# A change to a kernel

A Trainium2 kernel in raw Bass. Each change is traced through the code before it is run; then its result is given, and at the end why.

## The inputs

From the reference program:

~~~python
kernel_name = 'mk_seq_postln_d2_jaxref_r8_5e0c7b'
~~~

The reference program's inputs, by name, type and shape:

~~~text
L0_attn_x: float32 [4, 512, 256]
L0_attn_q_kernel: float32 [256, 256]
L0_attn_k_kernel: float32 [256, 64]
L0_attn_v_kernel: float32 [256, 64]
L0_attn_out_kernel: float32 [256, 256]
L0_ffn_w_gating: float32 [2, 256, 1024]
L0_ffn_w_linear: float32 [1024, 256]
L1_attn_Wq: float32 [256, 1024]
L1_attn_Wk: float32 [256, 1024]
L1_attn_Wv: float32 [256, 2048]
L1_attn_Wg: float32 [256, 2048]
L1_attn_Ws: float32 [256, 1024]
L1_attn_Wo: float32 [2048, 256]
L1_attn_g_norm_weight: float32 [128]
L1_ffn_SU_ug: float32 [256]
L1_ffn_SU_dp: float32 [1024]
L1_ffn_Wscale_ug: float32 [2048]
L1_ffn_Wscale_dp: float32 [256]
L1_ffn_W_up: float32 [1024, 256]
L1_ffn_W_gate: float32 [1024, 256]
L1_ffn_W_down: float32 [256, 1024]
~~~

## The kernel

This version passes the check below. Parts that the changes do not touch are left out, as marked.

~~~python
import numpy as np
import concourse.bass as bass
from concourse import mybir
from contextlib import ExitStack
BATCH, T, C = 4, 512, 256
TOK = 128
NCH = T // TOK
KT = C // 128
HEADS, KV, HD = 16, 4, 16
QK = C + KV * HD
QKV = C + 2 * KV * HD
FF = 1024
FT = FF // 128
H1, DK, DV = 16, 64, 128
PAIRS = H1 // 2
QKS, VG = 3 * 128, 4 * 128
LN_EPS, RMS_EPS, GNORM_EPS = 1e-5, 1e-6, 1e-5
CLAMP = 32.0
W_SCALE = 256.0
def build_program(nc, a, out):
    f32, f16, bf16, f8 = mybir.dt.float32, mybir.dt.float16, mybir.dt.bfloat16, mybir.dt.float8e4
    i32, u16 = mybir.dt.int32, mybir.dt.uint16
    MAGIC = 1.5 * 2.0 ** 20
    MAGIC_B16 = 1.5 * 2.0 ** 4
    ALU, ACT, AX = mybir.AluOpType, mybir.ActivationFunctionType, mybir.AxisListType
    ctx = ExitStack()
    with ctx:
        def sb(name, shape, dt=f32):
            return ctx.enter_context(nc.sbuf_tensor(name + "_sb", shape, dt))
        def sem(name):
            return ctx.enter_context(nc.semaphore(name))
# ... lines 32 to 39 left out
        w_out1 = sb("w_out1", [128, H1, C])
# ... lines 41 to 48 left out
        A_WORDS, B_WORDS = 16384, 25650
        region_a = sb("region_a", [128, A_WORDS])
        region_b = sb("region_b", [128, B_WORDS])
        at = [0]
        def view(words, pattern=None, **kw):
            v = region_b[:, at[0]:at[0] + words]
            at[0] += words
            assert at[0] <= B_WORDS
            return v.rearrange(pattern, **kw) if pattern else v
# ... lines 58 to 93 left out
        x_b16 = view(NCH * C // 2).bitcast(bf16).rearrange("p (c n) -> p c n", c=NCH)
        xt_b16 = view(KT * T // 2).bitcast(bf16).rearrange("p (k t) -> p k t", k=KT)
        gate_b16 = view(T).bitcast(bf16).rearrange("p (s t) -> p s t", s=2)
        gelu_g = view(T).bitcast(bf16).rearrange("p (s t) -> p s t", s=2)
        up_b16 = view(T).bitcast(bf16).rearrange("p (s t) -> p s t", s=2)
        hid = view(FT * T // 2).bitcast(bf16)
        hid_magic = view(T).bitcast(bf16)
        hid_sum = view(T).bitcast(bf16)
        hid_r = view(BATCH * FT * T // 2).bitcast(bf16)
        W_PART = KT * PAIRS * (QKS + VG) // BATCH
        w_hi, w_lo = (region_a[:, n * 2 * W_PART:(n + 1) * 2 * W_PART].bitcast(f16) for n in range(2))
        w1_raw = w_out1[:, :, :].rearrange("p h n -> p (h n)")[:, 0:W_PART]
        at[0] = 0
        ot = view(H1 * T, "p (h t) -> p h t", h=H1)
        spare = KT * PAIRS * (QKS + VG)
        xt_hi, xt_lo = (region_a[:, spare + n * T:spare + (n + 1) * T].bitcast(f16).rearrange("p (k t) -> p k t", k=KT)
                        for n in range(2))
        og = region_a[:, spare + KT * T:A_WORDS].rearrange("p (c h d) -> p c h d", c=NCH, h=2)
        qz, kt_, et, v1, gs = [], [], [], [], []
        for _ in range(2):
            qz.append(view(2 * T, "p (h t) -> p h t", h=2))
# ... lines 115 to 140 left out
        def view_a(words, k=None):
            v = region_a[:, at_a[0]:at_a[0] + words]
            at_a[0] += words
            return v.rearrange("p (k n) -> p k n", k=k) if k else v
# ... lines 145 to 153 left out
        ps = ctx.enter_context(nc.psum_tensor("ps", [128, 8, 512], f32))
        names = """consts_loaded w0_loaded ident_cast
            xt0_loaded qkv_done ssq_done var_done rstd_done v_copied qn_done ropeparts_done rope_done
            hi_done copies_done lo_done q4t_placed kz_placed q4t_copied kzt_copied pads_done kz_zeroed
            v_staged scores_done exp_done probs_free enc_copied enc_turned rden_done enc_done
            ff0_loaded w_magic_ready w_sum_ready w_raw_used enc_staged enc0_turned enc0_t_ready out0_done
            res_ready bn_ready moments_ready ln_var_ready ln_rstd_ready ln_ready
            x_magic_ready x_sum_ready x_b16_ready xb_turned xt_b16_ready gate0_done up0_done gate0_rounded up0_rounded gelu_ready hid_ready
            exp2_ready magic_ready hid_sum_ready hid_r_ready down0_done
            w1_loaded w1_scaled w1_hi_ready w1_split wo_loaded gnorm_folded xs_staged x_turned xt_ready xt_lo_ready
            q_done k_done s_done vg_done q_ready k_ready s_clipped e_ready vg_read gate_ready
            a_done a_masked k_turned e_turned ktok_ready etok_ready csum_ready cinv_ready
            dv_done dk_done statek_ready statev_ready ok_done okn_ready ok_turned top_ready shifted_ready
            pv_ready total_ready pv_turned pc_ready b_done b_masked o_done ssq1_ready total2_ready var1_ready
            gain_ready og_ready og_turned ot_ready wo_done
            w2_loaded wu_done wu_scaled wd_done wd_stage x4_staged x4_turned xt4_ready gate1_done up1_done silu_ready
            hid1_ready down1_done out_stored""".split()
        S = {n: sem(n) for n in names}
        (consts_loaded, w0_loaded, ident_cast, xt0_loaded, qkv_done, ssq_done, var_done, rstd_done, v_copied,
         qn_done, ropeparts_done, rope_done, hi_done, copies_done, lo_done, q4t_placed, kz_placed, q4t_copied,
         kzt_copied, pads_done, kz_zeroed, v_staged, scores_done, exp_done, probs_free, enc_copied,
         enc_turned, rden_done, enc_done, ff0_loaded, w_magic_ready, w_sum_ready, w_raw_used, enc_staged,
         enc0_turned, enc0_t_ready, out0_done, res_ready, bn_ready, moments_ready, ln_var_ready,
         ln_rstd_ready, ln_ready, x_magic_ready, x_sum_ready, x_b16_ready, xb_turned, xt_b16_ready,
         gate0_done, up0_done, gate0_rounded, up0_rounded, gelu_ready, hid_ready, exp2_ready, magic_ready,
         hid_sum_ready, hid_r_ready, down0_done, w1_loaded, w1_scaled, w1_hi_ready, w1_split, wo_loaded,
         gnorm_folded, xs_staged, x_turned, xt_ready, xt_lo_ready, q_done, k_done, s_done, vg_done, q_ready,
         k_ready, s_clipped, e_ready, vg_read, gate_ready, a_done, a_masked, k_turned, e_turned, ktok_ready,
         etok_ready, csum_ready, cinv_ready, dv_done, dk_done, statek_ready, statev_ready, ok_done, okn_ready,
         ok_turned, top_ready, shifted_ready, pv_ready, total_ready, pv_turned, pc_ready, b_done, b_masked,
         o_done, ssq1_ready, total2_ready, var1_ready, gain_ready, og_ready, og_turned, ot_ready, wo_done,
         w2_loaded, wu_done, wu_scaled, wd_done, wd_stage, x4_staged, x4_turned, xt4_ready, gate1_done,
         up1_done, silu_ready, hid1_ready, down1_done, out_stored) = [S[n] for n in names]
        UNITS = BATCH * KV
        PAIRSTEPS = 2 * NCH
        PRIMED = (qkv_done, enc0_turned, x_turned, s_done, lo_done, copies_done, kz_placed, hid_ready,
                  gate_ready, hid1_ready, rstd_done, hi_done, enc_turned, ln_ready, e_ready,
                  cinv_ready, pc_ready, total2_ready, var1_ready, kzt_copied, q4t_copied, enc_copied,
                  enc_done, xt_b16_ready, res_ready, up0_rounded, b_masked, ot_ready, og_ready)
        def primed(count):
            return count + 1
        TAIL, FRONT = 0, 1
        def ln_power(pool, n, s=TAIL):
            pool.wait_ge(ln_var_ready, n + 1)
            nc.gpsimd.tensor_tensor(ln_rstd[:, s], ln_var[:, s], half[:, 0:NCH], ALU.pow).then_inc(ln_rstd_ready, 1)
        def layer_norm_steps(dve, n, dst, s=TAIL):
            def statistics():
                dve.wait_ge(res_ready, primed(n + 1))
                for c in range(NCH):
                    last = nc.vector.bn_stats(bn[:, s, c, :], res[s][:, c, :])
                last.then_inc(bn_ready, 1)
            def variance():
                dve.wait_ge(bn_ready, n + 1)
                nc.vector.memset(wait_carrier[:, :], 0.0)
                for c in range(NCH):
                    last = nc.vector.bn_aggr(moments[:, s, c, :], bn[:, s, c, :])
                last.then_inc(moments_ready, 1)
                dve.wait_ge(moments_ready, n + 1)
                nc.vector.tensor_scalar(ln_var[:, s].unsqueeze(2), moments[:, s, :, 1:2], LN_EPS, None,
                                        ALU.add).then_inc(ln_var_ready, 1)
            def normalise():
                dve.wait_ge(ln_rstd_ready, n + 1)
                for c in range(NCH):
                    last = nc.vector.tensor_scalar(dst[:, c, :], res[s][:, c, :], moments[:, s, c, 0:1], ln_rstd[:, s, c:c + 1],
                                                   ALU.subtract, ALU.mult)
                last.then_inc(ln_ready, 1)
            return [statistics, variance, normalise]
        def layer_norm(dve, n, dst):
            for step in layer_norm_steps(dve, n, dst):
                step()
        def batch_of(tile, b):
            return tile[:, b] if isinstance(b, int) else tile[:, bass.ds(b, 1)].rearrange("p a c n -> p (a c) n")
        block = ctx.enter_context(nc.Block())
        @block.sync
        def _(sp):
# ... lines 229 to 237 left out
            for n in range(3):
                if n:
                    sp.wait_ge(w_raw_used, 2 * n)
                sp.dma_start(w_raw, a["w_ff0"][n]).then_inc(ff0_loaded, 16)
            def stage_enc(b):
                sp.wait_ge(enc0_turned, primed(b))
                for k in range(KV):
                    sp.dma_start(enc_now[:, :, k * 64:(k + 1) * 64],
                                 enc_all[:, bass.ds(b * KV + k, 1)].rearrange("p k c n -> p (k c) n")).then_inc(enc_staged, 16)
            sp.wait_ge(enc_done, primed(UNITS))
            for b in range(BATCH):
                stage_enc(b)
                if b:
                    sp.wait_ge(w1_split, b)
                sp.dma_start(w1_raw, a["w_all"][b]).then_inc(w1_loaded, 16)
            sp.wait_ge(w1_split, BATCH)
            sp.dma_start(w_out1[:, :, :], a["w_out1"]).then_inc(wo_loaded, 16)
            sp.dma_start(gnorm[:, :], a["gnorm"]).then_inc(wo_loaded, 16)
            sp.wait_ge(ln_ready, primed(2 * BATCH))
            with sp.Fori(0, BATCH) as b:
                sp.wait_ge(x_turned, primed(b))
                sp.dma_start(xs[:, :, :].rearrange("p c n -> p (c n)"),
                             x[:, bass.ds(b, 1)].rearrange("p a c n -> p (a c n)")).then_inc(xs_staged, 16)
            sp.wait_ge(vg_done, BATCH * PAIRS * NCH)
            for dst, src in ((wu_raw, a["w_ug"]), (wd_raw, a["w_down"]), (su_ug, a["su_ug"]), (su_dp, a["su_dp"]),
                             (ws_ug, a["ws_ug"]), (ws_dp, a["ws_dp"])):
                sp.dma_start(dst, src).then_inc(w2_loaded, 16)
            def stage_x4(b):
                sp.dma_start(xs[:, :, :].rearrange("p c n -> p (c n)"),
                             x[:, bass.ds(b, 1)].rearrange("p a c n -> p (a c n)")).then_inc(x4_staged, 16)
            def store(b):
                sp.wait_ge(ln_ready, primed(3 * BATCH + b + 1))
                sp.dma_start(out[:, bass.ds(b, 1)], x[:, bass.ds(b, 1)]).then_inc(out_stored, 16)
            sp.wait_ge(x_turned, primed(BATCH))
            sp.wait_ge(ln_ready, primed(2 * BATCH + 1))
            stage_x4(0)
            sp.wait_ge(ln_ready, primed(3 * BATCH))
            with sp.Fori(0, BATCH - 1) as b:
                sp.wait_ge(x4_turned, b + 1)
                stage_x4(b + 1)
                store(b)
            store(BATCH - 1)
            sp.wait_ge(out_stored, 16 * BATCH)
        @block.gpsimd
        def _(pool):
# ... lines 283 to 287 left out
            nc.gpsimd.memset(v_all[:, :, :, :, 17:32], 0.0)
            nc.gpsimd.memset(kz, 0.0).then_inc(pads_done, 1)
            pool.wait_ge(pads_done, 1)
            nc.gpsimd.memset(v_now, 0.0).then_inc(probs_free, 2)
            pool.wait_ge(probs_free, 2)
            with pool.Fori(0, BATCH) as b:
                pool.wait_ge(var_done, b + 1)
                nc.gpsimd.tensor_tensor(rstd0, var0, half[:, :].rearrange("p (k c) -> p k c", k=2),
                                        ALU.pow).then_inc(rstd_done, 1)
            v_flat = v_all.rearrange("p b k c d -> p (b k) c d")
            with pool.Fori(0, UNITS) as u:
                pool.wait_ge(v_copied, BATCH)
                pool.wait_ge(probs_free, u * NCH + 2)
                nc.gpsimd.tensor_tensor(v_now, v_flat[:, bass.ds(u, 1)].rearrange("p a c d -> p (a c) d"),
                                        zeros[:, :].rearrange("p (c d) -> p c d", c=NCH), ALU.add).then_inc(v_staged, 1)
            def round_x(b):
                pool.wait_ge(x_magic_ready, 2 * b + 2)
                nc.gpsimd.tensor_tensor(x_sum, batch_of(x, b).rearrange("p c n -> p (c n)"), x_magic, ALU.add).then_inc(x_sum_ready, 1)
                pool.wait_ge(x_sum_ready, b + 1)
                nc.gpsimd.tensor_tensor(x_b16.rearrange("p c n -> p (c n)"), x_sum, x_magic,
                                        ALU.subtract).then_inc(x_b16_ready, 1)
            def split_low(b):
                pool.wait_ge(w1_hi_ready, b + 1)
                hi, lo = ((w[:, b * W_PART:(b + 1) * W_PART] if isinstance(b, int) else w[:, bass.ds(b * W_PART, W_PART)])
                          for w in (w_hi, w_lo))
                nc.gpsimd.tensor_tensor(lo, w1_raw, hi, ALU.subtract).then_inc(w1_split, 1)
            ln_power(pool, 0, FRONT)
            round_x(0)
            ln_power(pool, 1, FRONT)
            round_x(1)
            split_low(0)
            with pool.Fori(1, BATCH - 1) as b:
                ln_power(pool, b * 2, FRONT)
                ln_power(pool, b * 2 + 1)
                round_x(b + 1)
# ... lines 323 to 325 left out
            ln_power(pool, 2 * BATCH - 1)
            pool.wait_ge(wo_loaded, 2 * 16)
            nc.gpsimd.tensor_scalar(w_out1[:, :, :], w_out1[:, :, :], gnorm[:, :], 0.5 / W_SCALE, ALU.mult,
                                    ALU.mult).then_inc(gnorm_folded, 1)
            pool.wait_ge(ln_ready, primed(2 * BATCH))
            nc.gpsimd.memset(qz[0], 0.0)
            nc.gpsimd.memset(qz[1], 0.0)
            nc.gpsimd.memset(pcz, 0.0).then_inc(pads_done, 1)
            with pool.Fori(0, BATCH) as b:
                def gain_power(it):
                    pool.wait_ge(var1_ready, primed(it + 1))
                    nc.gpsimd.tensor_tensor(gain, var1, half[:, :], ALU.pow).then_inc(gain_ready, 1)
                with pool.Fori(0, PAIRS) as p:
                    gain_power(b * PAIRS + p)
# ... lines 340 to 343 left out
        def _(act):
            act.wait_ge(pads_done, 1)
            def act_squares(b):
                for c in range(NCH):
                    act.wait_ge(qkv_done, primed(b * NCH + (c + 1)))
                    nc.scalar.activation(squares[:, c, 0:C], ps[:, c, 0:C], ACT.Square, accum_out=ssq0[:, 0, c:c + 1])
                    last = nc.scalar.activation(squares[:, c, C:QK], ps[:, c, C:QK], ACT.Square,
                                                accum_out=ssq0[:, 1, c:c + 1])
                    last.then_inc(ssq_done, 1)
                last = nc.scalar.copy(v_all[:, bass.ds(b, 1), :, :, 0:16].rearrange("p a k c d -> p c (a k) d"),
                                      ps[:, 0:4, QK:QKV].rearrange("p c (k d) -> p c k d", d=HD))
                last.then_inc(v_copied, 1)
            def act_high_parts(b):
                act.wait_ge(rope_done, b + 1)
                act.wait_ge(kz_placed, primed(b * NCH))
                qv = rope_a[:, :, 0:C].rearrange("p c (h d) -> p c h d", d=HD)
                kv = rope_a[:, :, C:QK].rearrange("p c (k d) -> p c k d", d=HD)
                nc.scalar.copy(q4[:, :, :, 0, :], qv)
                nc.scalar.copy(kz[:, :, :, 0, :], kv).then_inc(hi_done, 1)
                nc.scalar.copy(q4[:, :, :, 1, :], qv)
                for z in (2, 12, 14):
                    last = nc.scalar.copy(kz[:, :, :, z, :], kv)
                last.then_inc(copies_done, 1)
                for c in range(NCH):
                    act.wait_ge(q4t_placed, b * NCH + (c + 1))
                    q4t_b = q4t[:, bass.ds(b, 1)]
                    nc.scalar.copy(q4t_b[:, :, :, c * TOK:(c + 1) * TOK].rearrange("p a h t -> p (a h) t"),
                                   ps[:, 4 + c, :].bitcast(f16).rearrange("p (h t) -> p h t", h=8)).then_inc(q4t_copied, 1)
            act_squares(0)
            with act.Fori(0, BATCH - 1) as b:
                act_squares(b + 1)
                act_high_parts(b)
            act_high_parts(BATCH - 1)
            with act.Fori(0, UNITS) as u:
                for k in range(PAIRSTEPS):
                    act.wait_ge(scores_done, u * PAIRSTEPS + (k + 1))
                    act.wait_ge(probs_free, u * NCH + (k // 2 + 1))
                    nc.scalar.activation(probs[:, k % 4], ps[:, 2 * (k % 2):2 * (k % 2) + 2, :], ACT.Exp).then_inc(exp_done, 1)
            def act_enc_t(b):
                act.wait_ge(enc0_turned, primed(b + 1))
                nc.scalar.copy(enc_t, ps[:, 0:2, :]).then_inc(enc0_t_ready, 1)
            def act_xt_b16(b):
                act.wait_ge(xb_turned, b + 1)
                nc.scalar.copy(xt_b16.rearrange("p k t -> p (k t)"), ps[:, 0, :].bitcast(bf16)).then_inc(xt_b16_ready, 1)
            def act_ffn0(b, more=True):
                for m in range(FT):
                    act.wait_ge(gate0_done, b * FT + (m + 1))
                    act.wait_ge(hid_ready, primed(b * FT + max(m - 1, 0)))
                    nc.scalar.copy(gate_b16[:, m % 2], ps[:, 4 + 2 * (m % 2), :]).then_inc(gate0_rounded, 1)
                    act.wait_ge(up0_done, b * FT + (m + 1))
                    nc.scalar.copy(up_b16[:, m % 2], ps[:, 5 + 2 * (m % 2), :]).then_inc(up0_rounded, 1)
                    act.wait_ge(gate0_rounded, b * FT + (m + 1))
                    nc.scalar.activation(gelu_g[:, m % 2], gate_b16[:, m % 2], ACT.Gelu_apprx_tanh).then_inc(gelu_ready, 1)
                    if m == 1 and more:
                        act_enc_t(b + 1)
                    if m == 3:
                        act.wait_ge(w1_loaded, b * 16 + 16)
                        nc.scalar.activation(w1_raw, w1_raw, ACT.Copy, scale=W_SCALE).then_inc(w1_scaled, 1)
                    if m == 5:
                        act.wait_ge(w1_scaled, b + 1)
                        nc.scalar.copy(w_hi[:, b * W_PART:(b + 1) * W_PART] if isinstance(b, int)
                                       else w_hi[:, bass.ds(b * W_PART, W_PART)], w1_raw).then_inc(w1_hi_ready, 1)
                if more:
                    act_xt_b16(b + 1)
            act_enc_t(0)
            act_xt_b16(0)
            with act.Fori(0, BATCH - 1) as b:
                act_ffn0(b)
            act_ffn0(BATCH - 1, more=False)
            act.wait_ge(pads_done, 2)
            def act_turn_x(b):
                act.wait_ge(x_turned, primed(b + 1))
                nc.scalar.copy(xt_hi, ps[:, 0:2, :]).then_inc(xt_ready, 1)
            def act_project_steps(it, j):
                def queries():
                    act.wait_ge(q_done, it + 1)
                    nc.scalar.activation(qz[j][0:64, 0, :], ps[0:64, 0, :], ACT.Copy, scale=DK ** -0.5 / W_SCALE)
                    nc.scalar.activation(qz[j][64:128, 1, :], ps[64:128, 0, :], ACT.Copy,
                                         scale=DK ** -0.5 / W_SCALE).then_inc(q_ready, 1)
                def gates():
                    act.wait_ge(s_clipped, it + 1)
                    nc.scalar.activation(et[j], clipped, ACT.Exp, scale=1 / W_SCALE).then_inc(e_ready, 1)
                def values(c):
                    def f():
                        act.wait_ge(vg_done, it * NCH + (c + 1))
                        act.wait_ge(gate_ready, primed(it * NCH + max(c - 1, 0)))
                        nc.scalar.activation(v1[j][:, c, :], ps[:, c % 2, 0:256], ACT.Copy, scale=1 / W_SCALE)
                        nc.scalar.activation(tanh_g[:, c % 2], ps[:, c % 2, 256:512], ACT.Tanh,
                                             scale=0.5 / W_SCALE).then_inc(vg_read, 1)
                    return f
                return [queries, gates] + [values(c) for c in range(NCH)]
            def act_keep_o(it, p):
                act.wait_ge(og_turned, it + 1)
                for h in range(2):
                    last = nc.scalar.copy(ot[:, bass.ds(p * 2 + h, 1), :], ps[:, 1 + 4 * h:2 + 4 * h, :])
                last.then_inc(ot_ready, 1)
            def act_pair(it, p, nxt, before, turn_x=None):
                act.wait_ge(k_turned, it + 1)
                nc.scalar.copy(ktok.rearrange("p c n -> p (c n)"), ps[:, 4, 0:3 * 128]).then_inc(ktok_ready, 1)
                if turn_x:
                    turn_x()
# ... lines 445 to 479 left out
            def act_xt4(b):
                act.wait_ge(x4_turned, b + 1)
                nc.scalar.copy(xt4, ps[:, 0:2, :]).then_inc(xt4_ready, 1)
            def act_ffn1(b, more=True):
                for m in range(FT):
                    act.wait_ge(gate1_done, b * FT + (m + 1))
                    act.wait_ge(hid1_ready, primed(b * FT + max(m - 1, 0)))
                    nc.scalar.activation(silu_g[:, m % 2], ps[:, 4 + 2 * (m % 2), :], ACT.Silu,
                                         scale=ws_ug[:, FT + m:FT + m + 1]).then_inc(silu_ready, 1)
                if more:
                    act_xt4(b + 1)
# ... lines 491 to 495 left out
        def _(dve):
# ... lines 497 to 504 left out
            def variance0(b):
                dve.wait_ge(ssq_done, b * NCH + NCH)
                dve.wait_ge(rstd_done, primed(b))
                nc.vector.tensor_scalar(var0[:, 0], ssq0[:, 0], 16.0 / C, 16.0 * RMS_EPS, ALU.mult, ALU.add)
                nc.vector.tensor_scalar(var0[:, 1], ssq0[:, 1], 1.0 / 64, RMS_EPS, ALU.mult,
                                        ALU.add).then_inc(var_done, 1)
            def norm_and_rotate(b):
                dve.wait_ge(rstd_done, primed(b + 1))
                dve.wait_ge(v_copied, b + 1)
                nc.vector.tensor_tensor(qkn[:, :, 0:C], ps[:, 0:4, 0:C],
                                        rstd0[:, 0].unsqueeze(2).to_broadcast([128, NCH, C]), ALU.mult)
                nc.vector.tensor_tensor(qkn[:, :, C:QK], ps[:, 0:4, C:QK],
                                        rstd0[:, 1].unsqueeze(2).to_broadcast([128, NCH, 64]),
                                        ALU.mult).then_inc(qn_done, 1)
                dve.wait_ge(qn_done, b + 1)
                dve.wait_ge(lo_done, primed(b))
                dve.wait_ge(copies_done, primed(b))
                nc.vector.tensor_tensor(ra_h, qkn_h, cos_t.unsqueeze(2).to_broadcast([128, NCH, QK // HD, HD]), ALU.mult)
                nc.vector.tensor_tensor(rb_h[:, :, :, 0:hs], qkn_h[:, :, :, hs:HD],
                                        sin_t[:, :, 0:hs].unsqueeze(2).to_broadcast([128, NCH, QK // HD, hs]), ALU.mult)
                nc.vector.tensor_tensor(rb_h[:, :, :, hs:HD], qkn_h[:, :, :, 0:hs],
                                        sin_t[:, :, hs:HD].unsqueeze(2).to_broadcast([128, NCH, QK // HD, hs]),
                                        ALU.mult).then_inc(ropeparts_done, 1)
                dve.wait_ge(ropeparts_done, b + 1)
                nc.vector.tensor_tensor(rope_a, rope_a, rope_b, ALU.add).then_inc(rope_done, 1)
            def low_parts(b):
                dve.wait_ge(hi_done, primed(b + 1))
                qv = rope_a[:, :, 0:C].rearrange("p c (h d) -> p c h d", d=HD)
                kv = rope_a[:, :, C:QK].rearrange("p c (k d) -> p c k d", d=HD)
                for z in (2, 3):
                    nc.vector.tensor_tensor(q4[:, :, :, z, :], qv, q4[:, :, :, 0, :], ALU.subtract)
                for z in (1, 3, 13, 15):
                    last = nc.vector.tensor_tensor(kz[:, :, :, z, :], kv, kz[:, :, :, 0, :], ALU.subtract)
                last.then_inc(lo_done, 1)
            def keep_keys(b):
                for c in range(NCH):
                    dve.wait_ge(kz_placed, primed(b * NCH + (c + 1)))
                    kzt_b = kzt[:, bass.ds(b, 1)]
                    nc.vector.tensor_copy(kzt_b[:, :, :, :, c * TOK:(c + 1) * TOK].rearrange("p a k z t -> p (a k z) t"),
                                          ps[:, 4 + c, :].bitcast(f16).rearrange("p (h t) -> p h t", h=8)).then_inc(kzt_copied, 1)
            variance0(0)
            norm_and_rotate(0)
            variance0(1)
            low_parts(0)
            with dve.Fori(1, BATCH - 1) as b:
                norm_and_rotate(b)
                keep_keys(b - 1)
                variance0(b + 1)
                low_parts(b)
            norm_and_rotate(BATCH - 1)
            keep_keys(BATCH - 2)
            low_parts(BATCH - 1)
            keep_keys(BATCH - 1)
            def round_weights(n):
                dst = (w_ff0[:, 0, :], w_ff0[:, 1, :], w_lin0.rearrange("p k n -> p (k n)"))[n // 2]
                w = slice((n % 2) * 1024, (n % 2 + 1) * 1024)
                dve.wait_ge(ff0_loaded, 16 * (n // 2) + 16)
                if n:
# ... lines 563 to 569 left out
                dve.wait_ge(w_sum_ready, n + 1)
                nc.vector.tensor_tensor(dst[:, w], w_sum, w_magic, ALU.subtract).then_inc(w_raw_used, 1)
            def dve_unit(u):
                dve.wait_ge(probs_free, u * NCH + (NCH + 2))
# ... lines 574 to 592 left out
                def residual():
                    dve.wait_ge(out0_done, b + 1)
                    dve.wait_ge(ln_ready, primed(norms))
                    nc.vector.tensor_tensor(res[FRONT], x_b, ps[:, 0:2, :].rearrange("p s (c n) -> p (s c) n", c=2),
                                            ALU.add).then_inc(res_ready, 1)
                def power_of_two():
                    dve.wait_ge(ln_ready, primed(n + 1))
                    nc.vector.tensor_scalar(x_magic.bitcast(i32), x_flat.bitcast(i32), 0x7F800000, None,
                                            ALU.bitwise_and).then_inc(x_magic_ready, 1)
                def magic_number():
                    dve.wait_ge(x_magic_ready, magic + 1)
                    nc.vector.tensor_scalar(x_magic, x_magic, 2.0 ** -6, MAGIC, ALU.max, ALU.mult).then_inc(x_magic_ready, 1)
                return [residual] + layer_norm_steps(dve, n, x_b, FRONT) + [power_of_two, magic_number]
            def tail_steps(b, n, norms):
                def residual():
                    dve.wait_ge(down0_done, b + 1)
                    dve.wait_ge(ln_ready, primed(norms))
                    nc.vector.tensor_tensor(res[TAIL], batch_of(x, b), ps[:, 2:4, :].rearrange("p s (c n) -> p (s c) n", c=2),
                                            ALU.add).then_inc(res_ready, 1)
                return [residual] + layer_norm_steps(dve, n, batch_of(x, b))
# ... lines 613 to 650 left out
            def dve_turn_x(b):
                dve.wait_ge(xt_ready, b + 1)
                nc.vector.tensor_tensor(xt_lo, ps[:, 0:2, :], xt_hi, ALU.subtract).then_inc(xt_lo_ready, 1)
            def dve_project_steps(it, j):
                def keys():
                    dve.wait_ge(k_done, it + 1)
                    nc.vector.tensor_scalar(kt_[j], ps[:, 1, :], 1 / W_SCALE, None, ALU.mult).then_inc(k_ready, 1)
                def clip():
                    dve.wait_ge(s_done, primed(it + 1))
                    dve.wait_ge(e_ready, primed(it))
                    nc.vector.tensor_scalar(clipped, ps[:, 0, :], CLAMP * W_SCALE, -CLAMP * W_SCALE, ALU.min, ALU.max).then_inc(s_clipped, 1)
                def gate(c):
                    def f():
                        dve.wait_ge(vg_read, it * NCH + (c + 1))
                        nc.vector.scalar_tensor_tensor(gs[j][:, c, :], tanh_g[:, c % 2], 1.0, ps[:, c % 2, 256:512],
                                                       ALU.add, ALU.mult).then_inc(gate_ready, 1)
                    return f
                return [keys, clip] + [gate(c) for c in range(NCH)]
            mask_all = mask[:, :].unsqueeze(1).to_broadcast([128, 2 * NCH, TOK])
            def running_sum(it, j):
                dve.wait_ge(e_ready, primed(it + 1))
                dve.wait_ge(cinv_ready, primed(it))
                nc.vector.tensor_tensor_scan(csum, et[j], et[j], 0.0, ALU.add, ALU.bypass).then_inc(csum_ready, 1)
                dve.wait_ge(csum_ready, it + 1)
                dve.wait_ge(pc_ready, primed(it))
                nc.vector.reciprocal(cinv, csum).then_inc(cinv_ready, 1)
            def norm_and_gate(it, j):
                dve.wait_ge(gain_ready, it + 1)
                for c in range(NCH):
                    for h in range(2):
                        g = 2 * c + h
                        last = nc.vector.scalar_tensor_tensor(og[:, c, h, :], ps[:, 6 + c // 2, (g % 4) * DV:(g % 4 + 1) * DV],
                                                              gain[:, g:g + 1], gs[j][:, c, h * DV:(h + 1) * DV],
                                                              ALU.mult, ALU.mult)
                last.then_inc(og_ready, 1)
# ... lines 686 to 780 left out
                def butterfly(n, r, src, dst):
                    def f():
                        dve.wait_ge(wd_stage, n + 1)
                        sv, dv = (w.rearrange("p (a z r) n -> p a z (r n)", z=2, r=r) for w in (src, dst))
                        nc.vector.tensor_tensor(dv[:, :, 0], sv[:, :, 0], sv[:, :, 1], ALU.add)
                        nc.vector.tensor_tensor(dv[:, :, 1], sv[:, :, 0], sv[:, :, 1], ALU.subtract).then_inc(wd_stage, 1)
                    return f
                def scale_rows():
                    dve.wait_ge(wd_stage, 4)
                    nc.vector.scalar_tensor_tensor(wd_a, wd_b, FF ** -0.5, su_dp.unsqueeze(2).to_broadcast([128, FT, C]),
                                                   ALU.mult, ALU.mult).then_inc(wd_stage, 1)
                def scale_columns():
                    dve.wait_ge(wd_stage, 5)
                    nc.vector.tensor_tensor(w_dn, wd_a, ws_dp.unsqueeze(1).to_broadcast([128, FT, C]),
                                            ALU.mult).then_inc(wd_stage, 1)
                return [butterfly(0, 1, wd_a, wd_b), butterfly(1, 2, wd_b, wd_a), butterfly(2, 4, wd_a, wd_b),
                        scale_rows, scale_columns]
            def tail1_steps(b):
                def residual():
                    dve.wait_ge(down1_done, b + 1)
                    dve.wait_ge(ln_ready, primed(3 * BATCH + b))
                    nc.vector.tensor_tensor(res[TAIL], batch_of(x, b), ps[:, 2:4, :].rearrange("p s (c n) -> p (s c) n", c=2),
                                            ALU.add).then_inc(res_ready, 1)
                return [residual] + layer_norm_steps(dve, 3 * BATCH + b, batch_of(x, b))
            def dve_ffn1(b, between):
                for m in range(FT):
                    dve.wait_ge(silu_ready, b * FT + (m + 1))
                    dve.wait_ge(up1_done, b * FT + (m + 1))
                    nc.vector.scalar_tensor_tensor(hid1[:, m, :], ps[:, 5 + 2 * (m % 2), :], ws_ug[:, m:m + 1],
                                                   silu_g[:, m % 2], ALU.mult, ALU.mult).then_inc(hid1_ready, 1)
                    if m < len(between):
                        between[m]()
# ... lines 813 to 818 left out
        def _(pe):
            pe.wait_ge(ident_cast, 1)
            pe.wait_ge(w0_loaded, 4 * 16)
            def project_qkv(b):
                pe.wait_ge(xt0_loaded, b * 16 + 16)
                for c in range(NCH):
                    for k in range(KT):
                        last = nc.tensor.matmul(ps[:, c, 0:QKV], xt0[:, k, c * TOK:(c + 1) * TOK], w_qkv[:, k, :],
                                                start=(k == 0), stop=(k == KT - 1))
                    last.then_inc(qkv_done, 1)
# ... lines 829 to 856 left out
            def scores(u, k):
                sc, j = k // 2, k % 2
                for z in range(2):
                    last = nc.tensor.matmul(ps[:, 2 * (k % 2) + z, :], kzf[:, bass.ds(u * 1024 + (z * T + sc * TOK), TOK)],
                                            q4f[:, bass.ds(u * 1024 + j * T, T)], start=True, stop=True)
                last.then_inc(scores_done, 1)
            def turn_enc(u):
                pe.wait_ge(enc_copied, primed(u + 1))
                pe.wait_ge(enc_done, primed(u))
                for c in range(NCH):
                    last = nc.tensor.transpose(ps[:, 5, c * TOK:(c + 1) * TOK], enc_sb[:, c * TOK:(c + 1) * TOK], ident[:, :])
                last.then_inc(enc_turned, 1)
# ... lines 869 to 894 left out
            def turn_enc_now(b):
                pe.wait_ge(enc_staged, b * (16 * KV) + 16 * KV)
                for k in range(KT):
                    for c in range(NCH):
                        last = nc.tensor.transpose(ps[:, k, c * TOK:(c + 1) * TOK], enc_now[:, c, k * 128:(k + 1) * 128],
                                                   ident[:, :])
                last.then_inc(enc0_turned, 1)
            def project_out0(b):
                pe.wait_ge(enc0_t_ready, b + 1)
                for c in range(NCH):
                    for k in range(KT):
                        last = nc.tensor.matmul(ps[:, c // 2, (c % 2) * C:(c % 2 + 1) * C],
                                                enc_t[:, k, c * TOK:(c + 1) * TOK], w_out0[:, k, :],
                                                start=(k == 0), stop=(k == KT - 1))
                last.then_inc(out0_done, 1)
            def turn_x_b16(b):
                pe.wait_ge(x_b16_ready, b + 1)
                for k in range(KT):
                    for c in range(NCH):
                        last = nc.tensor.transpose(ps[:, 0, :].bitcast(bf16)[:, k * T + c * TOK:k * T + (c + 1) * TOK],
                                                   x_b16[:, c, k * 128:(k + 1) * 128], identb[:, :])
                last.then_inc(xb_turned, 1)
                pe.wait_ge(xt_b16_ready, primed(b + 1))
            def down0(b, norms=None):
                pe.wait_ge(hid_r_ready, (b + 1) * (FT // 2))
                if norms:
                    pe.wait_ge(res_ready, primed(norms))
                for c in range(NCH):
                    for k in range(FT):
                        at_k = k * T + c * TOK
                        w = (hid_r[:, b * FT * T + at_k:b * FT * T + at_k + TOK] if isinstance(b, int)
                             else hid_r[:, bass.ds(b * (FT * T) + at_k, TOK)])
                        last = nc.tensor.matmul(ps[:, 2 + c // 2, (c % 2) * C:(c % 2 + 1) * C], w, w_lin0[:, k, :],
                                                start=(k == 0), stop=(k == FT - 1))
                last.then_inc(down0_done, 1)
            def pe_ffn0(b, before=True, more=True):
                for m in range(FT):
                    pe.wait_ge(up0_rounded, primed(b * FT + max(m - 1, 0)))
                    for g, done in ((0, gate0_done), (1, up0_done)):
                        for k in range(KT):
                            last = nc.tensor.matmul(ps[:, 4 + 2 * (m % 2) + g, :],
                                                    w_ff0[:, k, g * FF + m * 128:g * FF + (m + 1) * 128], xt_b16[:, k, :],
                                                    start=(k == 0), stop=(k == KT - 1))
                        last.then_inc(done, 1)
                    if m == 1:
                        if more:
                            turn_enc_now(b + 1)
                        if before:
                            down0(b - 1)
                    if m == 2 and more:
                        project_out0(b + 1)
                if more:
                    turn_x_b16(b + 1)
            turn_enc_now(0)
            project_out0(0)
            turn_x_b16(0)
            pe_ffn0(0, before=False)
            with pe.Fori(1, BATCH - 1) as b:
                pe_ffn0(b)
            pe_ffn0(BATCH - 1, more=False)
            down0(BATCH - 1, 2 * BATCH - 1)
            pe.wait_ge(pads_done, 2)
            pe.wait_ge(w1_split, BATCH)
            def turn_x(b):
                pe.wait_ge(xs_staged, b * 16 + 16)
                pe.wait_ge(gate_ready, primed(b * (PAIRS * NCH)))
                for k in range(KT):
                    for c in range(NCH):
                        last = nc.tensor.transpose(ps[:, k, c * TOK:(c + 1) * TOK], xs[:, c, k * 128:(k + 1) * 128], ident[:, :])
                last.then_inc(x_turned, 1)
                pe.wait_ge(xt_ready, b + 1)
                pe.wait_ge(xt_lo_ready, b + 1)
            products = [(k, w, xp) for k in range(KT) for w, xp in ((w_hi, xt_hi), (w_lo, xt_hi), (w_hi, xt_lo))]
            def columns_of(w, k, p, first, n):
                return w[:, bass.ds(p * (QKS + VG) + (k * PAIRS * (QKS + VG) + first), n)]
            def pe_project_steps(it, p, j, turned=False):
                def project(bank, n, free, done):
                    def f():
                        free()
                        for i, (k, w, xp) in enumerate(products):
                            last = nc.tensor.matmul(ps[:, bank, :], columns_of(w, k, p, n * 128, 128), xp[:, k, :],
                                                    start=(i == 0), stop=(i == len(products) - 1))
                        last.then_inc(done, 1)
                    return f
                def values(c):
                    def f():
                        if c == 0:
                            pe.wait_ge(s_clipped, it + 1)
                        elif c == 1:
                            pe.wait_ge(k_ready, it + 1)
                            if turned:
                                pe.wait_ge(ot_ready, primed(it - 1))
                        else:
                            pe.wait_ge(gate_ready, primed(it * NCH + (c - 1)))
                        for i, (k, w, xp) in enumerate(products):
                            last = nc.tensor.matmul(ps[:, c % 2, :], xp[:, k, c * TOK:(c + 1) * TOK],
                                                    columns_of(w, k, p, QKS, VG), start=(i == 0), stop=(i == len(products) - 1))
                        last.then_inc(vg_done, 1)
                    return f
                return [project(0, 0, lambda: pe.wait_ge(gate_ready, primed(it * NCH)), q_done),
                        project(1, 1, lambda: None, k_done),
                        project(0, 2, lambda: pe.wait_ge(q_ready, it + 1), s_done)] + [values(c) for c in range(NCH)]
            def turn_o(it):
                pe.wait_ge(og_ready, primed(it + 1))
                for h in range(2):
                    for c in range(NCH):
                        last = nc.tensor.transpose(ps[:, 1 + 4 * h, c * TOK:(c + 1) * TOK], og[:, c, h, :], ident[:, :])
                last.then_inc(og_turned, 1)
# ... lines 1003 to 1085 left out
                def place(c, h):
                    return ps[:, 6 + c // 2, ((c % 2) * 2 + h) * DV:((c % 2) * 2 + h + 1) * DV]
# ... lines 1088 to 1098 left out
                def heads(first, end):
                    for h in range(first, end):
                        for c in range(NCH):
                            last = nc.tensor.matmul(ps[:, 2 + c // 2, (c % 2) * C:(c % 2 + 1) * C],
                                                    ot[:, h, c * TOK:(c + 1) * TOK], w_out1[:, h, :],
                                                    start=(h == 0 and c % 2 == 0), stop=(h == H1 - 1 and c % 2 == 1))
                    return last
# ... lines 1106 to 1147 left out
            def turn_x4(b):
                pe.wait_ge(x4_staged, b * 16 + 16)
                for k in range(KT):
                    for c in range(NCH):
                        last = nc.tensor.transpose(ps[:, k, c * TOK:(c + 1) * TOK], xs[:, c, k * 128:(k + 1) * 128], ident[:, :])
                last.then_inc(x4_turned, 1)
            def pe_ffn1(b, more=True):
# ... lines 1155 to 1167 left out
                for k in range(FT):
# ... lines 1169 to 1172 left out
                    for c in range(NCH):
                        last = nc.tensor.matmul(ps[:, 2 + c // 2, (c % 2) * C:(c % 2 + 1) * C],
                                                hid1[:, k, c * TOK:(c + 1) * TOK], w_dn[:, k, :],
                                                start=(k == 0 and c % 2 == 0), stop=(k == FT - 1 and c % 2 == 1))
                last.then_inc(down1_done, 1)
            pe.wait_ge(wu_scaled, 2)
            turn_x4(0)
            pe.wait_ge(wd_stage, 1)
            with pe.Fori(0, BATCH - 1) as b:
                pe_ffn1(b)
            pe_ffn1(BATCH - 1, more=False)
def kernel(**inputs):
# ... lines 1185 to 1188 left out
    def rows(m):
        return np.ascontiguousarray(m.reshape(-1, 128, m.shape[-1]).transpose(1, 0, 2))
    def columns(v):
        return np.ascontiguousarray(v.reshape(-1, 128).T)
# ... lines 1193 to 1203 left out
        "su_dp": columns(w["L1_ffn_SU_dp"]),
        "ws_ug": columns(w["L1_ffn_Wscale_ug"]),
        "ws_dp": np.broadcast_to(w["L1_ffn_Wscale_dp"], (128, C)),
    }
    gating = w["L0_ffn_w_gating"].transpose(1, 0, 2).reshape(KT, 128, 2 * FF)
    a["w_ff0"] = np.stack([gating[0], gating[1], rows(w["L0_ffn_w_linear"]).reshape(128, FT * C)])
    heads = [("L1_attn_Wq", 2 * DK), ("L1_attn_Wk", 2 * DK), ("L1_attn_Ws", 2 * DK), ("L1_attn_Wv", 2 * DV),
             ("L1_attn_Wg", 2 * DV)]
    w_all = np.concatenate([w[n].reshape(KT, 128, PAIRS, d) for n, d in heads], 3).transpose(1, 0, 2, 3)
    a["w_all"] = w_all.reshape(128, BATCH, -1).transpose(1, 0, 2)
    a["ident"] = np.eye(128, dtype=f32)
    a["mask"] = np.triu(np.ones((128, 128), f32))
    h = np.ones((1, 1), f32)
    while len(h) < 128:
        h = np.block([[h, h], [h, -h]])
    a["had"] = np.stack([h, -h], 1)
    inv_freq = f32(1) / f32(10000) ** (np.arange(0, HD, 2, dtype=f32) / f32(HD))
    angle = np.arange(T, dtype=f32)[:, None] * inv_freq[None, :]
    for n, t in (("cos", [np.cos(angle), np.cos(angle)]), ("sin", [-np.sin(angle), np.sin(angle)])):
# ... lines 1223 to 1225 left out
    for n, v in a.items():
        v = np.ascontiguousarray(v)
        arrays[f"in_{n}"] = v
        views[n] = nc.dram_tensor(f"in_{n}", v.shape, mybir.dt.from_np(v.dtype), kind="ExternalInput").ap()
    out = nc.dram_tensor("out_x", (128, BATCH, NCH, C), mybir.dt.float32, kind="ExternalOutput").ap()
# ... lines 1231 to 1234 left out
~~~

## The check

Each version is built for the chip and then run in the instruction-level simulator with its race detector on. The run must end, and the outputs must be finite and agree with the reference within bounds. A version can fail by a data race, a semaphore race, a deadlock, NaN or inf, wrong values, a read of memory that it has not written, or a refusal by the build. The simulator fills memory that was never written with NaN and refuses most reads of bytes that still belong to an earlier tile.

## Change 1, to the kernel above

~~~diff
--- before.py
+++ after.py
@@ -100,9 +100,11 @@
         hid_magic = view(T).bitcast(bf16)
         hid_sum = view(T).bitcast(bf16)
         hid_r = view(BATCH * FT * T // 2).bitcast(bf16)
-        W_PART = KT * PAIRS * (QKS + VG) // BATCH
-        w_hi, w_lo = (region_a[:, n * 2 * W_PART:(n + 1) * 2 * W_PART].bitcast(f16) for n in range(2))
-        w1_raw = w_out1[:, :, :].rearrange("p h n -> p (h n)")[:, 0:W_PART]
+        W_ALL = KT * PAIRS * (QKS + VG)
+        PARTS = 2 * BATCH
+        W_PART = W_ALL // PARTS
+        w_hi, w_lo = (region_a[:, n * (W_ALL // 2):(n + 1) * (W_ALL // 2)].bitcast(f16) for n in range(2))
+        w1_raw = [w_out1[:, :, :].rearrange("p h n -> p (h n)")[:, n * W_PART:(n + 1) * W_PART] for n in range(2)]
         at[0] = 0
         ot = view(H1 * T, "p (h t) -> p h t", h=H1)
         spare = KT * PAIRS * (QKS + VG)
@@ -160,7 +162,7 @@
             res_ready bn_ready moments_ready ln_var_ready ln_rstd_ready ln_ready
             x_magic_ready x_sum_ready x_b16_ready xb_turned xt_b16_ready gate0_done up0_done gate0_rounded up0_rounded gelu_ready hid_ready
             exp2_ready magic_ready hid_sum_ready hid_r_ready down0_done
-            w1_loaded w1_scaled w1_hi_ready w1_split wo_loaded gnorm_folded xs_staged x_turned xt_ready xt_lo_ready
+            w1_even_loaded w1_odd_loaded w1_scaled w1_hi_ready w1_split wo_loaded gnorm_folded xs_staged x_turned xt_ready xt_lo_ready
             q_done k_done s_done vg_done q_ready k_ready s_clipped e_ready vg_read gate_ready
             a_done a_masked k_turned e_turned ktok_ready etok_ready csum_ready cinv_ready
             dv_done dk_done statek_ready statev_ready ok_done okn_ready ok_turned top_ready shifted_ready
@@ -176,14 +178,14 @@
          enc0_turned, enc0_t_ready, out0_done, res_ready, bn_ready, moments_ready, ln_var_ready,
          ln_rstd_ready, ln_ready, x_magic_ready, x_sum_ready, x_b16_ready, xb_turned, xt_b16_ready,
          gate0_done, up0_done, gate0_rounded, up0_rounded, gelu_ready, hid_ready, exp2_ready, magic_ready,
-         hid_sum_ready, hid_r_ready, down0_done, w1_loaded, w1_scaled, w1_hi_ready, w1_split, wo_loaded,
-         gnorm_folded, xs_staged, x_turned, xt_ready, xt_lo_ready, q_done, k_done, s_done, vg_done, q_ready,
-         k_ready, s_clipped, e_ready, vg_read, gate_ready, a_done, a_masked, k_turned, e_turned, ktok_ready,
-         etok_ready, csum_ready, cinv_ready, dv_done, dk_done, statek_ready, statev_ready, ok_done, okn_ready,
-         ok_turned, top_ready, shifted_ready, pv_ready, total_ready, pv_turned, pc_ready, b_done, b_masked,
-         o_done, ssq1_ready, total2_ready, var1_ready, gain_ready, og_ready, og_turned, ot_ready, wo_done,
-         w2_loaded, wu_done, wu_scaled, wd_done, wd_stage, x4_staged, x4_turned, xt4_ready, gate1_done,
-         up1_done, silu_ready, hid1_ready, down1_done, out_stored) = [S[n] for n in names]
+         hid_sum_ready, hid_r_ready, down0_done, w1_even_loaded, w1_odd_loaded, w1_scaled, w1_hi_ready,
+         w1_split, wo_loaded, gnorm_folded, xs_staged, x_turned, xt_ready, xt_lo_ready, q_done, k_done,
+         s_done, vg_done, q_ready, k_ready, s_clipped, e_ready, vg_read, gate_ready, a_done, a_masked,
+         k_turned, e_turned, ktok_ready, etok_ready, csum_ready, cinv_ready, dv_done, dk_done, statek_ready,
+         statev_ready, ok_done, okn_ready, ok_turned, top_ready, shifted_ready, pv_ready, total_ready,
+         pv_turned, pc_ready, b_done, b_masked, o_done, ssq1_ready, total2_ready, var1_ready, gain_ready,
+         og_ready, og_turned, ot_ready, wo_done, w2_loaded, wu_done, wu_scaled, wd_done, wd_stage, x4_staged,
+         x4_turned, xt4_ready, gate1_done, up1_done, silu_ready, hid1_ready, down1_done, out_stored) = [S[n] for n in names]
         UNITS = BATCH * KV
         PAIRSTEPS = 2 * NCH
         PRIMED = (qkv_done, enc0_turned, x_turned, s_done, lo_done, copies_done, kz_placed, hid_ready,
@@ -246,11 +248,17 @@
                                  enc_all[:, bass.ds(b * KV + k, 1)].rearrange("p k c n -> p (k c) n")).then_inc(enc_staged, 16)
             sp.wait_ge(enc_done, primed(UNITS))
             for b in range(BATCH):
-                stage_enc(b)
-                if b:
-                    sp.wait_ge(w1_split, b)
-                sp.dma_start(w1_raw, a["w_all"][b]).then_inc(w1_loaded, 16)
-            sp.wait_ge(w1_split, BATCH)
+                if b == 0:
+                    stage_enc(0)
+                for n in (2 * b, 2 * b + 1):
+                    if b:
+                        sp.wait_ge(w1_split, n - 1)
+                    sp.dma_start(w1_raw[n % 2], a["w_all"][n]).then_inc((w1_even_loaded, w1_odd_loaded)[n % 2], 16)
+                if b == 0:
+                    stage_enc(1)
+                if b < BATCH - 2:
+                    stage_enc(b + 2)
+            sp.wait_ge(w1_split, PARTS)
             sp.dma_start(w_out1[:, :, :], a["w_out1"]).then_inc(wo_loaded, 16)
             sp.dma_start(gnorm[:, :], a["gnorm"]).then_inc(wo_loaded, 16)
             sp.wait_ge(ln_ready, primed(2 * BATCH))
@@ -307,10 +315,10 @@
                 nc.gpsimd.tensor_tensor(x_b16.rearrange("p c n -> p (c n)"), x_sum, x_magic,
                                         ALU.subtract).then_inc(x_b16_ready, 1)
             def split_low(b):
-                pool.wait_ge(w1_hi_ready, b + 1)
-                hi, lo = ((w[:, b * W_PART:(b + 1) * W_PART] if isinstance(b, int) else w[:, bass.ds(b * W_PART, W_PART)])
-                          for w in (w_hi, w_lo))
-                nc.gpsimd.tensor_tensor(lo, w1_raw, hi, ALU.subtract).then_inc(w1_split, 1)
+                for n in range(2):
+                    pool.wait_ge(w1_hi_ready, b * 2 + (n + 1))
+                    hi, lo = (w[:, bass.ds(b * (2 * W_PART) + n * W_PART, W_PART)] for w in (w_hi, w_lo))
+                    nc.gpsimd.tensor_tensor(lo, w1_raw[n], hi, ALU.subtract).then_inc(w1_split, 1)
             ln_power(pool, 0, FRONT)
             round_x(0)
             ln_power(pool, 1, FRONT)
@@ -364,6 +372,7 @@
                 for z in (2, 12, 14):
                     last = nc.scalar.copy(kz[:, :, :, z, :], kv)
                 last.then_inc(copies_done, 1)
+            def act_keep_queries(b):
                 for c in range(NCH):
                     act.wait_ge(q4t_placed, b * NCH + (c + 1))
                     q4t_b = q4t[:, bass.ds(b, 1)]
@@ -371,9 +380,11 @@
                                    ps[:, 4 + c, :].bitcast(f16).rearrange("p (h t) -> p h t", h=8)).then_inc(q4t_copied, 1)
             act_squares(0)
             with act.Fori(0, BATCH - 1) as b:
+                act_high_parts(b)
                 act_squares(b + 1)
-                act_high_parts(b)
+                act_keep_queries(b)
             act_high_parts(BATCH - 1)
+            act_keep_queries(BATCH - 1)
             with act.Fori(0, UNITS) as u:
                 for k in range(PAIRSTEPS):
                     act.wait_ge(scores_done, u * PAIRSTEPS + (k + 1))
@@ -396,13 +407,13 @@
                     nc.scalar.activation(gelu_g[:, m % 2], gate_b16[:, m % 2], ACT.Gelu_apprx_tanh).then_inc(gelu_ready, 1)
                     if m == 1 and more:
                         act_enc_t(b + 1)
-                    if m == 3:
-                        act.wait_ge(w1_loaded, b * 16 + 16)
-                        nc.scalar.activation(w1_raw, w1_raw, ACT.Copy, scale=W_SCALE).then_inc(w1_scaled, 1)
-                    if m == 5:
-                        act.wait_ge(w1_scaled, b + 1)
-                        nc.scalar.copy(w_hi[:, b * W_PART:(b + 1) * W_PART] if isinstance(b, int)
-                                       else w_hi[:, bass.ds(b * W_PART, W_PART)], w1_raw).then_inc(w1_hi_ready, 1)
+                    if m in (2, 5):
+                        act.wait_ge((w1_even_loaded, w1_odd_loaded)[m // 5], b * 16 + 16)
+                        nc.scalar.activation(w1_raw[m // 5], w1_raw[m // 5], ACT.Copy, scale=W_SCALE).then_inc(w1_scaled, 1)
+                    if m in (3, 6):
+                        act.wait_ge(w1_scaled, b * 2 + m // 3)
+                        nc.scalar.copy(w_hi[:, bass.ds(b * (2 * W_PART) + (m // 6) * W_PART, W_PART)],
+                                       w1_raw[m // 6]).then_inc(w1_hi_ready, 1)
                 if more:
                     act_xt_b16(b + 1)
             act_enc_t(0)
@@ -544,13 +555,13 @@
                                           ps[:, 4 + c, :].bitcast(f16).rearrange("p (h t) -> p h t", h=8)).then_inc(kzt_copied, 1)
             variance0(0)
             norm_and_rotate(0)
+            low_parts(0)
             variance0(1)
-            low_parts(0)
             with dve.Fori(1, BATCH - 1) as b:
                 norm_and_rotate(b)
                 keep_keys(b - 1)
+                low_parts(b)
                 variance0(b + 1)
-                low_parts(b)
             norm_and_rotate(BATCH - 1)
             keep_keys(BATCH - 2)
             low_parts(BATCH - 1)
@@ -954,7 +965,7 @@
             pe_ffn0(BATCH - 1, more=False)
             down0(BATCH - 1, 2 * BATCH - 1)
             pe.wait_ge(pads_done, 2)
-            pe.wait_ge(w1_split, BATCH)
+            pe.wait_ge(w1_split, PARTS)
             def turn_x(b):
                 pe.wait_ge(xs_staged, b * 16 + 16)
                 pe.wait_ge(gate_ready, primed(b * (PAIRS * NCH)))
@@ -1210,7 +1221,7 @@
     heads = [("L1_attn_Wq", 2 * DK), ("L1_attn_Wk", 2 * DK), ("L1_attn_Ws", 2 * DK), ("L1_attn_Wv", 2 * DV),
              ("L1_attn_Wg", 2 * DV)]
     w_all = np.concatenate([w[n].reshape(KT, 128, PAIRS, d) for n, d in heads], 3).transpose(1, 0, 2, 3)
-    a["w_all"] = w_all.reshape(128, BATCH, -1).transpose(1, 0, 2)
+    a["w_all"] = w_all.reshape(128, 2 * BATCH, -1).transpose(1, 0, 2)
     a["ident"] = np.eye(128, dtype=f32)
     a["mask"] = np.triu(np.ones((128, 128), f32))
     h = np.ones((1, 1), f32)
~~~

### Trace

1. Hunks in order.
   - `W_ALL`, `PARTS`, new `W_PART`; `w_hi`/`w_lo` bounds in `region_a`; `w1_raw` becomes two views of `w_out1`.
   - `w1_loaded` becomes `w1_even_loaded` and `w1_odd_loaded`, in the names string and in the unpacking.
   - Sync loop: eight weight loads, new placing of `stage_enc`, final wait on `PARTS`.
   - Pool `split_low`: two parts per batch.
   - ACT: `act_high_parts` is cut in two with `act_keep_queries`; order in the loop becomes high parts, squares, keep queries.
   - ACT `act_ffn0`: scale at m 2 and 5, high copy at m 3 and 6.
   - DVE: `low_parts` goes before `variance0` of the next batch.
   - PE waits for `w1_split` at `PARTS`.
   - Host: `w_all` reshaped to 2*BATCH parts.

2. Sizes. `W_ALL` = 2*8*896 = 14336, `PARTS` = 8, `W_PART` = 1792. `w_hi` is words 0:7168 and `w_lo` 7168:14336, as before (2*3584 = 7168). Each holds 14336 f16. The raw views are words 0:1792 and 1792:3584 of the 4096 in `w_out1`. Host part n is [128, 1792] and lands at f16 offset n*1792; `b * (2 * W_PART) + n * W_PART` reaches 3*3584+1792 = 12544, ending at 14336. Part order concatenates to the same flat row that `columns_of` reads.

3. Names. The string and the tuple both have even, odd, `w1_scaled`, `w1_hi_ready`, `w1_split` in that order, so unpacking matches. The string grows by one name to roughly 145, under the 256 on the core given by the Trainium skill's overview page, of which some are reserved.

4. Sync by hand.
   - b=0: `stage_enc(0)`, load 0 (even), load 1 (odd), `stage_enc(1)`, `stage_enc(2)`.
   - b=1: load 2 after split>=1, load 3 after split>=2, `stage_enc(3)`.
   - b=2: load 4 after 3, load 5 after 4.
   - b=3: load 6 after 5, load 7 after 6.
   
   Load n reuses the buffer of part n-2, and split>=n-1 means parts 0..n-2 are finished. The Pool read in split n-2 itself follows `w1_hi_ready`, hence the ACT scale and copy. No overwrite is early.

5. Can two DMAs fill one semaphore out of turn? The Trainium skill's DMA page warns of two in flight on one semaphore. Loads 0 and 1 fly together but on different ones. Load 2 on even follows split>=1, which follows ACT's wait even>=16. Load 3 likewise follows odd>=16. One load per semaphore is in flight.

6. ACT indices. m=2: index 0, wait even>=b*16+16. m=3: `m // 3` = 1, scaled>=2b+1, `m // 6` = 0. m=5: index 1, odd. m=6: scaled>=2b+2, index 1. `w1_hi_ready` reaches 2b+1 then 2b+2, which are `split_low`'s thresholds. b=0 gives 1,2; b=3 gives 7,8; `w1_split` ends at 8. Pool operands keep their types and memories.

7. Does ACT stall on a load that needs Pool, with Pool needing ACT? Batch 1, m=2 needs even>=32, thus split>=1. Pool reaches `split_low(0)` after `round_x(1)`. ACT leaves batch 0 only after `xb_turned` 2, which needs `x_b16_ready` 2, so `round_x(1)` has run; hi parts 1 and 2 exist. Load 2 also stands after `stage_enc(2)`, which waits `enc0_turned`>=3; PE gives it in `pe_ffn0(0)` at m=1. Batch 2 needs split>=3: part of the split of batch 1, whose call is in left-out lines 323 to 325; the old m=3 wait for load 2 needed the same call. Load 4 also follows `stage_enc(3)`, waiting for 4, met at m=1 of `pe_ffn0(1)`. Batch 3 needs splits 5 and 6, from batch 2's hi copies. No cycle in the printed lines.

8. Does PE starve for `enc_now`? `turn_enc_now(2)` wants `enc_staged`>=192; `stage_enc(2)` follows turn 1 directly. `turn_enc_now(3)` wants 256; `stage_enc(3)` follows splits 1 and 2, made from batch 0. Each stage waits for `enc0_turned` of the previous one, so `enc_now` is free before it is overwritten.

9. Is the earlier write of `w_hi` (m=3) over live data? `q4t` and `kzt` hold 16384 f16 each, which fits region_a of 16384 words exactly; their placing is in left-out lines. The write follows the raw load, which follows `sp.wait_ge(enc_done, primed(UNITS))`, so attention scores are over under either m.

10. ACT and DVE reorder, first trip. DVE `norm_and_rotate(0)` gives `rope_done` 1. ACT `act_high_parts(0)` passes (`kz_placed` primed 1) and gives `hi_done`, releasing `low_parts(0)`. ACT then runs `act_squares(1)`, needing `qkv_done` of batch 1. Could PE be holding that projection behind `q4t_copied`? Its loop is left out, but in the old ACT order squares 1 came before high parts 0, so a projection behind turning batch 0 would already have hung. The new order asks no more. DVE `variance0(1)` waits ssq>=8, supplied; Pool gives rstd; `norm_and_rotate(1)` has `lo_done` 2 and `copies_done` 2.

11. Middle trip, b=1. DVE: norm 1, `keep_keys(0)` waiting for kz placed. ACT has finished squares 1 without needing norm 1, then keeps queries 0, PE places kz 0, DVE copies. ACT `act_high_parts(1)` waits rope>=2 and `kz_placed`>=5, both met; `low_parts(1)` follows; squares 2, then `variance0(2)`. Last: ACT high parts 3 waits rope>=4, and norm 3 rests on squares 3 from trip b=2. `keep_keys(2)` rests on keep queries 2, before high parts 3. All close.

12. New overlaps. `ssq0` rewritten by squares b+1: it now follows rope b+1, which follows `variance0(b)`. `low_parts(b)` writes q4/kz after `hi_done`, which ACT raises only after `kz_placed` of batch b-1. `rope_a` is rewritten under `lo_done` and `copies_done`. `rstd0` rewriting follows `variance0(b+1)`, itself after `qn_done` b+1 was waited for. `squares` now overlaps `low_parts(b)` and PE turning; its placement is left out and nothing printed makes it alias them.

13. PSUM: banks 4 to 7 are read by ACT after `q4t_placed` and by DVE after `kz_placed`, the chain through PE per c being the same. Banks 0 to 3: DVE norm waits `v_copied`, so ACT reads end first. No new same-bank pairing appears.

14. Weighing. No printed line yields a fault. The riskiest new access is the reload of `w1_raw[n % 2]`, closed by `sp.wait_ge(w1_split, n - 1)`; next is the ACT reorder, closed by `rope_done`, `kz_placed` and the old order's demand on PE. The residual risk is in the left-out placements and PE loop. The forecast is a pass.

Verdict before the run: it passes the check (chance of passing: 87 in 100).

### Result

The version passed the check.

## Why change 1 passed

A near version failed with a semaphore race:

~~~text
SemaphoreRace: Activation (I-609) waits for semaphore $159 w1_loaded >= 48, which can be met by SP (I-101) (incremented it to 48) and also by SP (I-103) (incremented it to 64): on hardware the wait may pass after either.
~~~

From that version to this one (the hunks that bear on the fault; 2 others are left out):

~~~diff
--- before.py
+++ after.py
@@ -254,5 +254,5 @@
                     if b:
                         sp.wait_ge(w1_split, n - 1)
-                    sp.dma_start(w1_raw[n % 2], a["w_all"][n]).then_inc(w1_loaded, 16)
+                    sp.dma_start(w1_raw[n % 2], a["w_all"][n]).then_inc((w1_even_loaded, w1_odd_loaded)[n % 2], 16)
                 if b == 0:
                     stage_enc(1)
@@ -409,5 +409,5 @@
                         act_enc_t(b + 1)
                     if m in (2, 5):
-                        act.wait_ge(w1_loaded, b * 32 + 16 * (m // 2))
+                        act.wait_ge((w1_even_loaded, w1_odd_loaded)[m // 5], b * 16 + 16)
                         nc.scalar.activation(w1_raw[m // 5], w1_raw[m // 5], ACT.Copy, scale=W_SCALE).then_inc(w1_scaled, 1)
                     if m in (3, 6):
~~~

The place most likely to break was the weight reload. At batch 1, SP issues load 2 after `sp.wait_ge(w1_split, n - 1)` at 1 and load 3 at 2. Neither threshold depends on ACT's batch 1 scaling, so both loads can be in flight while ACT waits for load 2.

The near version counted both on `w1_loaded`. Its wait `b * 32 + 16 * (m // 2)` is 48 at b=1, m=2. The message says SP I-101, which took the count to 48, and SP I-103, which took it to 64, can each meet it. They are loads 2 and 3. The deciding rule comes from the message and agrees with the Trainium skill's DMA page: a DMA's engines finish independently, so two DMAs in flight on one semaphore can fill the count early, hence one semaphore per in-flight slot.

Here `(w1_even_loaded, w1_odd_loaded)[n % 2]` gives each buffer its own count. The wait `b * 16 + 16` is 32 on the even semaphore, and only load 2 can supply it. Load 4 needs `w1_split` >= 3, so part 2 must be scaled, copied and split first, after that wait. The odd side closes the same way. The reload threshold also keeps each overwrite behind the Pool read of the old part.

The trace in hindsight. Step 5 decided it: it asked whether two DMAs can fill one semaphore and closed this with the even and odd counts; step 4 supplied the thresholds. Step 3 is false in "roughly 145": the old names string holds 125 names and the new one 126, still below the 256 on the core, of which some are reserved. Steps 7, 9, 10, 11, 12 and 13 rested partly on left-out lines: Pool's middle `split_low` calls, buffer placements and PE's turning and projection loops. The simulator pass settles those doubts for the simulated run; it does not settle them for the chip.

To carry over. When one buffer's DMA loads become two alternating buffers, check for each wait whether the next load can already be in flight on the same semaphore, ordered neither after the wait nor after the increments that the wait counts. If it can, give each slot its own semaphore, with the next load on it ordered after the consumer's wait or after the increments that the wait counts.
